# A change to a kernel

A Trainium2 kernel in Tile for eight cores. Each change is traced through the code before it is run; then its result is given, and at the end why.

## The inputs

From the reference program:

~~~python
kernel_name = 'mk_recurrent_d1_jaxref_r8_3e0b0f'
~~~

The reference program's inputs, by name, type and shape, before any split over the cores:

~~~text
L0_attn_x: bfloat16 [8, 512, 128]
L0_attn_Wq: bfloat16 [128, 128]
L0_attn_Wk: bfloat16 [128, 128]
L0_attn_Wv: bfloat16 [128, 128]
L0_attn_Wo: bfloat16 [128, 128]
L0_attn_compressibility: bfloat16 [16, 1, 1]
L0_attn_phase_threshold: bfloat16 [16, 1, 1]
L0_ffn_norm1_w: bfloat16 [128]
L0_ffn_norm2_w: bfloat16 [128]
L0_ffn_wq: bfloat16 [128, 128]
L0_ffn_wk: bfloat16 [128, 128]
L0_ffn_wv: bfloat16 [128, 128]
L0_ffn_wo: bfloat16 [128, 128]
L0_ffn_router_w: bfloat16 [128, 8]
L0_ffn_sh_gate: bfloat16 [128, 256]
L0_ffn_sh_up: bfloat16 [128, 256]
L0_ffn_sh_down: bfloat16 [256, 128]
L0_ffn_e_gate: bfloat16 [8, 128, 256]
L0_ffn_e_up: bfloat16 [8, 128, 256]
L0_ffn_e_down: bfloat16 [8, 256, 128]
~~~

## The kernel

This version passes the check below.

~~~python
import numpy as np
import ml_dtypes
import concourse.bass as bass
import concourse.tile as tile
from concourse import mybir
F32 = mybir.dt.float32
BF = mybir.dt.bfloat16
F16 = mybir.dt.float16
AF = mybir.ActivationFunctionType
OP = mybir.AluOpType
AX = mybir.AxisListType
RSQ8 = 8.0**-0.5
SHIFT = -141.0
LIM_MAX = 127000.0
LIM_MEAN = 1100.0
def input_shard_spec():
    return {"L0_attn_x": (("core_a", "core_b", "hbm"), None, None)}
def _consts():
    p = np.arange(128)
    ident = np.eye(128, dtype=np.float32)
    causal = np.where(p[:, None] <= p[None, :], 0.0, -1e30).astype(np.float32)
    oneB = np.stack([(p % 4 == 3) & (p % 32 < 8), SHIFT * (p % 32 == 3)], axis=1).astype(np.float32)
    maskA = (((p[:, None] % 32) // 16 == np.arange(2)[None, :]) & (p[:, None] % 16 < 8)).astype(np.float32)
    oneA = (((p[:, None] % 32) // 16 == np.arange(2)[None, :]) & (p[:, None] % 16 == 8)).astype(np.float32)
    iota = np.tile(np.arange(8, dtype=np.float32)[None, :], (128, 1))
    selA = np.zeros((16, 2, 128), np.float32)
    for g in range(2):
        for pp in range(128):
            selA[4 * (pp // 32) + 2 * g + (pp % 32) // 16, g, pp] = 1.0
    rowA = np.stack([p % 16 < 8, p % 16 == 8] * 2, axis=1)
    f32 = np.concatenate([oneB, maskA, oneA, iota, rowA, ident], axis=1).astype(np.float32)
    selE = np.zeros((128, 8, 128), np.float32)
    for e in range(8):
        selE[e, e, :] = 1.0
    hsel = (4 * (p // 32) + p % 4)[:, None] == np.arange(16)[None, :]
    bf = np.concatenate([ident, causal, causal, hsel], axis=1)
    b16 = ml_dtypes.bfloat16
    return f32, selA.reshape(16, 256), bf.astype(b16), selE.reshape(128, 1024).astype(b16)
def kernel(tc, ins, outs):
    nc = tc.nc
    out = outs[0]
    cf_np, sA_np, cb_np, sE_np = _consts()
    cf_d = nc.inline_tensor(cf_np, name="consts_f")
    sA_d = nc.inline_tensor(sA_np, name="consts_sa")
    cb_d = nc.inline_tensor(cb_np, name="consts_b")
    sE_d = nc.inline_tensor(sE_np, name="consts_se")
    I = {k[3:]: v[tuple(slice(None) for _ in v.shape)] for k, v in ins.items()}
    with (
        tc.sbuf_pool(name="cst", bufs=1) as cst,
        tc.sbuf_pool(name="wrk", bufs=2) as wrk,
        tc.psum_pool(name="pss", bufs=3) as pss,
        tc.psum_pool(name="psa", bufs=1) as psa,
    ):
        def sb(name, shape, dt=F32):
            return cst.tile(list(shape), dt, name=name)
        def ps2(dt=F32):
            return pss.tile([128, 2, 512 if dt == F32 else 1024], dt, tag="s", name="s")
        def bankof(tag, shape=(128, 512), dt=F32):
            return psa.tile(list(shape), dt, tag=tag, name=tag)
        x = sb("x", [128, 4, 128], BF)
        nc.sync.dma_start(out=x[:], in_=I["attn_x"][0].rearrange("(p t) d -> p t d", t=4))
        cb = sb("cb", cb_np.shape, BF)
        nc.scalar.dma_start(out=cb[:], in_=cb_d[:, :])
        wA = sb("wA", [128, 4, 128], BF)
        small = sb("small", [128, 4], BF)
        nc.scalar.dma_start(out=small[0:16, 2:3], in_=I["attn_compressibility"].rearrange("h a b -> h (a b)"))
        nc.sync.dma_start(out=wA[:, 0, :], in_=I["attn_Wq"][:, :])
        nc.scalar.dma_start(out=small[0:16, 3:4], in_=I["attn_phase_threshold"].rearrange("h a b -> h (a b)"))
        nc.sync.dma_start(out=wA[:, 1, :], in_=I["attn_Wk"][:, :])
        nc.scalar.preload_act_table_set("natural_log_exp_and_others")
        selA = sb("selA", [16, 256])
        nc.sync.dma_start(out=selA[:], in_=sA_d[:, :])
        cf = sb("cf", cf_np.shape)
        nc.sync.dma_start(out=cf[:], in_=cf_d[:, :])
        wB = sb("wB", [128, 4, 128], BF)
        nc.gpsimd.dma_start(out=wA[:, 2, :], in_=I["attn_Wv"][:, :])
        nc.gpsimd.dma_start(out=wB[:, 0, :], in_=I["ffn_wq"][:, :])
        nc.sync.dma_start(out=wB[:, 1, :], in_=I["ffn_wk"][:, :])
        nc.sync.dma_start(out=small[:, 0:1], in_=I["ffn_norm1_w"].unsqueeze(1))
        nc.sync.dma_start(out=wB[:, 2, :], in_=I["ffn_wv"][:, :])
        nc.sync.dma_start(out=wA[:, 3, :], in_=I["attn_Wo"][:, :])
        nc.sync.dma_start(out=wB[:, 3, :], in_=I["ffn_wo"][:, :])
        nc.sync.dma_start(out=small[:, 1:2], in_=I["ffn_norm2_w"].unsqueeze(1))
        rw = sb("rw", [128, 8], BF)
        nc.sync.dma_start(out=rw[:], in_=I["ffn_router_w"][:, :])
        selE = sb("selE", [128, 1024], BF)
        nc.sync.dma_start(out=selE[:], in_=sE_d[:, :])
        gw = sb("gw", [128, 9, 256], BF)
        uw = sb("uw", [128, 9, 256], BF)
        dw = sb("dw", [128, 9, 2, 128], BF)
        nc.sync.dma_start(out=gw[:, 8, :], in_=I["ffn_sh_gate"][:, :])
        nc.sync.dma_start(out=uw[:, 8, :], in_=I["ffn_sh_up"][:, :])
        nc.sync.dma_start(out=dw[:, 8], in_=I["ffn_sh_down"].rearrange("(f p) d -> p f d", p=128))
        oneB, qshift, maskA, oneA, iota = cf[:, 0:1], cf[:, 1:2], cf[:, 2:4], cf[:, 4:6], cf[:, 6:14]
        rowA, identf = cf[:, 14:18], cf[:, 18:146]
        identb, causal, hsel = cb[:, 0:128], cb[:, 128:384], cb[:, 384:400]
        zero = sb("zero", [128, 512], BF)
        nc.gpsimd.memset(zero[:].bitcast(F32), 0.0)
        cT = sb("cT", [128, 256], BF)
        nc.gpsimd.memset(cT[:].bitcast(F32), 0.0)
        mhalf = sb("mhalf", [128, 2])
        nc.gpsimd.memset(mhalf[:], -0.5)
        wqA = sb("wqA", [128, 2, 128], BF)
        wkA = sb("wkA", [128, 2, 128], BF)
        nc.gpsimd.memset(wqA[:].bitcast(F32), 0.0)
        nc.gpsimd.memset(wkA[:].bitcast(F32), 0.0)
        qkB = sb("qkB", [128, 2, 4, 512], BF)
        wqk = sb("wqk", [128, 2, 4, 8, 4], BF)
        vA = sb("vA", [128, 16, 2, 96], BF)
        vB = sb("vB", [128, 16, 2, 96], F16)
        for v in (vA, vB):
            nc.gpsimd.memset(v[:, :, :, 16:48].bitcast(F32), 0.0)
            for mh in range(2):
                nc.gpsimd.memset(v[:, :, mh, :].rearrange("p a (m c) -> p a m c", c=48)[:, :, :, 8:16], 1.0)
        prologue = tc.manual_schedule()
        prologue.__enter__()
        st = sb("st", [128, 4, 6])
        mv = sb("mv", [128, 4, 2])
        for t in range(4):
            nc.vector.bn_stats(st[:, t, :], x[:, t, :])
        for t in range(4):
            nc.vector.bn_aggr(mv[:, t, :], st[:, t, :])
        vv = sb("vv", [128, 2, 4])
        nc.vector.tensor_scalar(vv[:, 0, :], mv[:, :, 1], 1e-5, None, op0=OP.add)
        nc.vector.tensor_scalar(vv[:, 1, :], mv[:, :, 1], 1.0 + 1e-6, 1e-11, op0=OP.mult, op1=OP.add)
        lv, rr, sv = sb("lv", [128, 2, 4]), sb("rr", [128, 2, 4]), sb("sv", [16, 8])
        nc.scalar.activation(lv[:], vv[:], AF.Ln)
        nc.scalar.activation(sv[:, 0:1], small[0:16, 2:3], AF.Abs)
        nc.scalar.activation(rr[:], lv[:], AF.Exp, scale=-0.5)
        nc.scalar.activation(sv[:, 1:2], sv[:, 0:1], AF.Exp, scale=-1.0)
        nc.scalar.activation(sv[:, 2:3], sv[:, 1:2], AF.Ln, bias=1.0)
        rA, rB = rr[:, 0, :], rr[:, 1, :]
        xn = sb("xn", [128, 4, 128], BF)
        hn = sb("hn", [128, 4, 128])
        xn32 = sb("xn32", [128, 4, 128])
        def xn_op(t):
            nc.vector.tensor_scalar(xn[:, t, :], x[:, t, :], mv[:, t, 0:1], rA[:, t : t + 1], op0=OP.subtract, op1=OP.mult)
        xn_op(0)
        xn_op(1)
        nc.vector.tensor_scalar(sv[:, 3:4], small[0:16, 2:3], 0.0, 1e-6, op0=OP.max, op1=OP.add)
        nc.vector.tensor_tensor(sv[:, 4:5], sv[:, 2:3], sv[:, 3:4], op=OP.add)
        xn_op(2)
        nc.vector.reciprocal(sv[:, 5:6], sv[:, 4:5])
        xn_op(3)
        nc.vector.tensor_scalar(sv[:, 6:7], sv[:, 5:6], RSQ8, None, op0=OP.mult)
        nc.vector.scalar_tensor_tensor(sv[:, 7:8], small[0:16, 3:4], -1.0, sv[:, 5:6], op0=OP.mult, op1=OP.mult)
        for t in range(4):
            nc.vector.tensor_scalar(hn[:, t, :], x[:, t, :], mv[:, t, 0:1], rB[:, t : t + 1], op0=OP.subtract, op1=OP.mult)
        idle = bankof("accA")
        def warm(*cols, dst=idle):
            for n in cols:
                nc.tensor.matmul(dst[:, 0:n], lhsT=zero[:, 0:128], rhs=zero[:, 0:n], start=True, stop=True)
        warm(512, 512, 512)
        ptw = ps2(BF)
        for n in range(2):
            warm(*((), (512,))[n])
            nc.tensor.transpose(ptw[:, 0, 128 * n : 128 * n + 128], wA[:, n, :], identb)
        for n, dst in enumerate((wqA, wkA)):
            src = ptw[:, 0, 128 * n : 128 * n + 128].rearrange("p (i g c) -> p g i c", i=4, g=2)
            for g in range(2):
                d = dst[:, g, :].rearrange("p (c s) -> p c s", s=16)[:, :, 0:8]
                nc.scalar.activation(d, src[:, g].rearrange("p i (b d) -> p i b d", b=2), AF.Copy)
        pxt = ps2(BF)
        for t in range(4):
            warm(*((512, 512), (), (512,), (128,))[t])
            nc.tensor.transpose(pxt[:, 0, 128 * t : 128 * t + 128], xn[:, t, :], identb)
        xT = sb("xT", [128, 512], BF)
        nc.scalar.activation(xT[:].rearrange("c (p t) -> c t p", t=4), pxt[:, 0, 0:512].rearrange("c (t p) -> c t p", t=4), AF.Copy)
        psc = ps2()
        for g in range(2):
            nc.tensor.matmul(psc[:, 0, 2 * g : 2 * g + 2], lhsT=selA[:, 128 * g : 128 * g + 128], rhs=sv[:, 6:8], start=True, stop=True)
        warm(512, 384)
        sbA = sb("sbA", [128, 4])
        nc.vector.tensor_tensor(sbA[:], psc[:, 0, 0:4], rowA, op=OP.mult)
        nc.scalar.preload_act_table_set("sigmoid_and_others")
        nrm = sb("nrm", [128, 2])
        nc.gpsimd.tensor_copy(nrm[:, 0:1], small[:, 0:1])
        for n in range(2):
            nc.gpsimd.tensor_copy(wqk[:, n], wB[:, n, :].rearrange("p (i m d) -> p i d m", i=4, m=4))
        nc.gpsimd.tensor_copy(qkB[:, 0].rearrange("p m q -> p (m q)"), qshift.broadcast_to([128, 2048]))
        nc.gpsimd.tensor_copy(qkB[:, 1].rearrange("p m q -> p (m q)"), oneB.broadcast_to([128, 2048]))
        prologue.__exit__(None, None, None)
        qA = sb("qA", [128, 2, 512], BF)
        kA = sb("kA", [128, 4, 512], BF)
        def projA_q(g):
            pq = bankof("accB")[:]
            nc.tensor.matmul(pq, lhsT=wqA[:, g, :], rhs=xT[:], start=True, stop=True)
            nc.vector.tensor_scalar(qA[:, g, :], pq, sbA[:, 2 * g : 2 * g + 1], sbA[:, 2 * g + 1 : 2 * g + 2], op0=OP.mult, op1=OP.add)
        def projA_k(g):
            pk = ps2()[:, 0, :] if g == 0 else bankof("accA")[:]
            nc.tensor.matmul(pk, lhsT=wkA[:, g, :], rhs=xT[:], start=True, stop=True)
            for b in range(2):
                if g == 0:
                    nc.scalar.activation(kA[:, b, :], pk, AF.Identity, bias=oneA[:, b : b + 1], scale=maskA[:, b : b + 1])
                else:
                    nc.vector.tensor_scalar(kA[:, 2 + b, :], pk, maskA[:, b : b + 1], oneA[:, b : b + 1], op0=OP.mult, op1=OP.add)
        wvo = sb("wvo", [128, 2, 128], BF)
        hT = sb("hT", [128, 512], BF)
        hL = sb("hL", [128, 512], BF)
        qk2 = sb("qk2", [128, 2, 2, 512], BF)
        def wv_prep(tag):
            ptv = bankof(tag, (128, 1024), BF)
            for n in range(2):
                nc.tensor.transpose(ptv[:, 128 * n : 128 * n + 128], wA[:, 2 + n, :], identb)
            nc.vector.tensor_copy(wvo[:].rearrange("p n c -> p (n c)"), ptv[:, 0:256])
        def h_prep(tag):
            pht = bankof(tag)
            for t in range(4):
                nc.tensor.transpose(pht[:, 128 * t : 128 * t + 128], hn[:, t, :], identf)
            nc.vector.tensor_scalar(hT[:], pht[:], nrm[:, 0:1], None, op0=OP.mult)
            nc.vector.scalar_tensor_tensor(hL[:], pht[:], nrm[:, 0:1], hT[:], op0=OP.mult, op1=OP.subtract)
        def vproj(dst, parts, w, tag):
            pv = bankof(tag)
            for t in range(4):
                for n, lhs in enumerate(parts):
                    nc.tensor.matmul(pv[:, 128 * t : 128 * t + 128], lhsT=lhs[:, 128 * t : 128 * t + 128], rhs=w, start=n == 0, stop=n == len(parts) - 1)
            src = pv[:].rearrange("p (a h m c) -> p a h m c", a=16, h=2, m=2)
            for mh in range(2):
                d = dst[:, :, mh, :].rearrange("p a (m c) -> p a m c", c=48)[:, :, :, 0:8]
                nc.vector.tensor_copy(d, src[:, :, mh])
        def projB(n, tag):
            pq = bankof(tag)
            w = wqk[:, n].rearrange("p i d m -> p (i d m)")
            nc.tensor.matmul(pq[:], lhsT=w, rhs=hT[:], start=True, stop=False)
            nc.tensor.matmul(pq[:], lhsT=w, rhs=hL[:], start=False, stop=True)
            if n == 0:
                nc.vector.tensor_copy(qk2[:, n, 0, :], pq[:])
            else:
                nc.vector.tensor_scalar(qk2[:, n, 0, :], pq[:], 1.0, 0.0, op0=OP.mult, op1=OP.add, accum_out=gd[:, 0:1])
            nc.gpsimd.tensor_tensor(sq[:, n, :], qk2[:, n, 0, :], qk2[:, n, 0, :], op=OP.mult)
            nc.vector.tensor_tensor(qk2[:, n, 1, :], pq[:], qk2[:, n, 0, :], op=OP.subtract)
            scr = tc.dram_tile([2, 128, 512], BF, name=f"scr{n}")
            nc.sync.dma_start(out=scr.rearrange("a p q -> p a q"), in_=qk2[:, n])
            scrs[n] = scr
        scrs = {}
        def spread():
            for n in range(2):
                for r, part in enumerate(((0, 0, 1), (0, 1, 0))[n]):
                    dst = qkB[:].rearrange("(j r) n m q -> j r n (m q)", r=4)[:, r, n]
                    nc.sync.dma_start(out=dst, in_=scrs[n][part].rearrange("(j m) q -> j (m q)", m=4))
        def expert_loads():
            for h in range(2):
                es = slice(4 * h, 4 * h + 4)
                nc.sync.dma_start(out=gw[:, es, :], in_=I["ffn_e_gate"][es].rearrange("e d f -> d e f"))
                nc.sync.dma_start(out=uw[:, es, :], in_=I["ffn_e_up"][es].rearrange("e d f -> d e f"))
                nc.sync.dma_start(
                    out=dw[:, es].rearrange("p e f d -> p (e f) d"),
                    in_=I["ffn_e_down"][es].rearrange("e (f p) d -> p (e f) d", p=128),
                )
        sq = sb("sq", [128, 2, 512], BF)
        gd = sb("gd", [128, 1])
        km = sb("km", [128, 1], BF)
        gh = sb("gh", [16, 8])
        flag = sb("flag", [1, 1], mybir.dt.int32)
        def guard_norms(n):
            if n == 0:
                nc.vector.scalar_tensor_tensor(km[:], gd[:], 512.0**-2, gd[:], op0=OP.mult, op1=OP.mult)
            pn = bankof(("accB", "accA")[n])
            nc.tensor.matmul(pn[0:16, :], lhsT=hsel, rhs=sq[:, n, :], start=True, stop=True)
            nc.vector.reduce_max(gh[:, n : n + 1], pn[0:16], axis=AX.X)
        def guard_sums():
            pm = bankof("accB")
            nc.tensor.matmul(pm[0:16, 0:1], lhsT=hsel, rhs=km[:], start=True, stop=True)
            nc.vector.scalar_tensor_tensor(gh[:, 2:3], pm[0:16, 0:1], LIM_MAX / LIM_MEAN, gh[:, 1:2], op0=OP.mult, op1=OP.max)
            nc.vector.tensor_tensor(gh[:, 3:4], gh[:, 2:3], gh[:, 0:1], op=OP.mult)
            nc.vector.tensor_scalar(gh[:, 4:5], gh[:, 3:4], LIM_MAX, None, op0=OP.is_gt)
        def guard_flag():
            pf = bankof("accB")
            nc.tensor.matmul(pf[0:1, 0:1], lhsT=gh[:, 4:5], rhs=gh[:, 4:5], start=True, stop=True)
            nc.vector.tensor_copy(flag[:], pf[0:1, 0:1])
        def guard():
            eng = (mybir.EngineType.PE, mybir.EngineType.DVE, mybir.EngineType.SP)
            bad = nc.values_load(flag[0:1, 0:1], engines=eng, min_val=0, max_val=16)
            with tc.If(bad > 0):
                Mx = sb("Mx", [128, 4, 4, 4])
                for m in range(4):
                    for qt in range(4):
                        for p in range(2):
                            ps = ps2()
                            for j in range(2):
                                r = slice(32 * (2 * p + j), 32 * (2 * p + j) + 32)
                                nc.tensor.matmul(ps[:, j, :], lhsT=qkB[r, 0, m, 128 * qt : 128 * qt + 128], rhs=qkB[r, 1, m, :], start=True, stop=True)
                            nc.vector.reduce_max(Mx[:, qt, m, 2 * p : 2 * p + 2], ps[:], axis=AX.X)
                Mb = sb("Mb", [128, 2, 4, 16], BF)
                mv_ = Mx[:].rearrange("p t m i -> p t (m i)")
                nc.vector.tensor_scalar(mv_, mv_, -1.0, SHIFT, op0=OP.mult, op1=OP.add)
                nc.vector.tensor_copy(Mb[:, 0], mv_)
                nc.vector.tensor_tensor(Mb[:, 1], mv_, Mb[:, 0], op=OP.subtract)
                Mt = sb("Mt", [16, 2, 512], BF)
                for n in range(2):
                    pt = ps2(BF)
                    for qt in range(4):
                        nc.tensor.transpose(pt[0:16, 0, 128 * qt : 128 * qt + 128], Mb[:, n, qt, :], identb)
                    nc.vector.tensor_copy(Mt[:, n, :], pt[0:16, 0, 0:512])
                for n in range(2):
                    for m in range(4):
                        nc.sync.dma_start(out=qkB[:].rearrange("(i s) n m q -> i s n m q", s=32)[:, 3 + 4 * n, 0, m, :], in_=Mt[4 * m : 4 * m + 4, n, :])
        acc = {}
        def bank(key, tag):
            if key not in acc:
                acc[key] = bankof(tag)
            return acc[key]
        def vsl(v, kt, i, m):
            return v[:, kt * 4 + i, m // 2, 32 * (m % 2) : 32 * (m % 2) + 32]
        def s_B(hf, m, kp, p):
            ps = ps2()
            for k in range(2):
                kt = 2 * kp + k
                for j in range(2):
                    i = 2 * p + j
                    r = slice(32 * i, 32 * i + 32)
                    nc.tensor.matmul(ps[:, j, 256 * k : 256 * k + 256], lhsT=qkB[r, 1, m, 128 * kt : 128 * kt + 128], rhs=qkB[r, 0, m, 256 * hf : 256 * hf + 256], start=True, stop=True)
            return ps
        def act_B(hf, m, kp, p, ps):
            P = wrk.tile([128, 2, 2, 256], BF, tag="PB", name="PB", bufs=5)
            nc.scalar.activation(P[:].rearrange("p a b c -> p (a b c)"), ps[:].rearrange("p a b -> p (a b)"), AF.Exp, scale=RSQ8)
            return P
        def av_B(hf, m, kp, Ps):
            X = bank(("B", hf), "accB")
            for k in range(2):
                kt = 2 * kp + k
                first, last = (m % 2 == 0 and kt == 0), (m % 2 == 1 and kt == 3)
                for i in range(4):
                    nc.tensor.matmul(X[32 * i : 32 * i + 32, 256 * (m // 2) : 256 * (m // 2) + 256], lhsT=vsl(vB, kt, i, m), rhs=Ps[i // 2][:, i % 2, k, :], start=first, stop=last, skip_group_check=True)
        A_N = (512, 512, 256)
        A_D = (128, 256, 128)
        A_P = (((0, 0, 0, 512),), ((3, 0, 384, 128), (1, 128, 128, 384)), ((2, 0, 256, 256),))
        def s_A(m, p, kind):
            ps = ps2()
            for kt, c, q0, nq in A_P[kind]:
                for j in range(2):
                    i = 2 * p + j
                    r = slice(32 * i, 32 * i + 32)
                    nc.tensor.matmul(ps[:, j, c : c + nq], lhsT=kA[r, m, 128 * kt : 128 * kt + 128], rhs=qA[r, m // 2, q0 : q0 + nq], start=c == 0, stop=False, skip_group_check=True)
            nd = A_D[kind]
            for j in range(2):
                nc.tensor.matmul(ps[:, j, 0:nd], lhsT=identb, rhs=causal[:, 0:nd], start=False, stop=True, skip_group_check=True)
            return ps
        def act_A(m, p, kind, ps):
            n = A_N[kind]
            T = wrk.tile([128, 2, 256 if n == 256 else 512], F32, tag=f"T{n}", name="T", bufs=4 if n == 256 else 11)
            nc.scalar.activation(T[:, :, 0:n], ps[:, :, 0:n], AF.Sigmoid, scale=2.0)
            return T
        pool_n = (4, 5, 10, 11, 16, 17, 22, 23)
        def dve_A(m, p, kind, T, pool):
            n = A_N[kind]
            P = wrk.tile([128, 2, 512], BF, tag="PA", name="PA", bufs=11)
            if pool:
                U = wrk.tile([128, 2, 256], F32, tag="U", name="U", bufs=1)
                nc.gpsimd.tensor_tensor(U[:], T[:], T[:], op=OP.mult)
                nc.gpsimd.tensor_tensor(P[:, :, 0:n], U[:], T[:], op=OP.subtract)
            else:
                nc.vector.scalar_tensor_tensor(P[:, :, 0:n], T[:, :, 0:n], -1.0, T[:, :, 0:n], op0=OP.add, op1=OP.mult)
            return P
        def av_A(m, p, kind, P):
            X = bank(("A", m // 2), "accA")
            for kt, c, q0, nq in A_P[kind]:
                first = m % 2 == 0 and kt == 0
                last = m % 2 == 1 and kt == 2
                for j in range(2):
                    i = 2 * p + j
                    nc.tensor.matmul(X[32 * i : 32 * i + 32, q0 : q0 + nq], lhsT=vsl(vA, kt, i, m), rhs=P[:, j, c : c + nq], start=first, stop=last, skip_group_check=True)
        ZA = sb("ZA", [128, 16, 32], F16)
        sA = sb("sA", [128, 512])
        def finish_A(mh):
            X = bank(("A", mh), "accA")
            TX = wrk.tile([128, 16, 2, 16], F32, tag="TX", name="TX", bufs=2)
            nc.vector.transpose(TX[:].rearrange("p a b c -> p (a b c)"), X[:])
            rd = wrk.tile([128, 16, 2], F32, tag="rd", name="rd", bufs=2)
            nc.vector.tensor_scalar(rd[:], TX[:, :, :, 8], -2.5e-7, None, op0=OP.add)
            nc.vector.reciprocal(rd[:], rd[:])
            zz = ZA[:].rearrange("p a (h m d) -> p a h m d", h=2, m=2)[:, :, mh]
            nc.vector.tensor_tensor(zz, TX[:, :, :, 0:8], rd[:].unsqueeze(3).broadcast_to([128, 16, 2, 8]), op=OP.mult)
        ctxA = sb("ctxA", [128, 512], F16)
        def ctx_A():
            nc.vector.transpose(ctxA[:], ZA[:].rearrange("p a b -> p (a b)"))
        def post_A():
            cv = ctxA[:].rearrange("c (p t) -> c t p", t=4)
            pa = bankof("accA")
            for t in range(4):
                nc.tensor.matmul(pa[:, 128 * t : 128 * t + 128], lhsT=cv[:, t, :], rhs=wvo[:, 1, :], start=True, stop=True)
            nc.vector.tensor_copy(sA[:], pa[:])
        X2 = sb("X2", [128, 512])
        h2b = sb("h2b", [128, 512], BF)
        xe = sb("xe", [128, 8, 256], BF)
        cw = sb("cw", [128, 2, 8])
        def chain(hf):
            def pb(dt=F32):
                return bankof(("accA", "accB")[hf], (128, 512) if dt == F32 else (128, 1024), dt)[:]
            def w(name, shape, dt=F32):
                return wrk.tile(list(shape), dt, tag=name, name=name, bufs=2)
            hs = slice(256 * hf, 256 * hf + 256)
            cs = [slice(256 * hf + 128 * t, 256 * hf + 128 * t + 128) for t in range(2)]
            ctx, X = w("ctxB", [128, 256], F16), bank(("B", hf), "accB")
            TX = w("TXB", [128, 2, 8, 2, 16])
            nc.vector.transpose(TX[:].rearrange("p h a b c -> p (h a b c)"), X[:])
            rd = w("rdB", [128, 2, 8, 2])
            nc.vector.reciprocal(rd[:], TX[:, :, :, :, 8])
            Z = w("ZB", [128, 8, 32], F16)
            for mh in range(2):
                zz = Z[:].rearrange("p a (h m d) -> p a h m d", h=2, m=2)[:, :, mh]
                nc.vector.tensor_tensor(zz, TX[:, mh, :, :, 0:8], rd[:, mh].unsqueeze(3).broadcast_to([128, 8, 2, 8]), op=OP.mult)
            nc.vector.transpose(ctx[:], Z[:].rearrange("p a b -> p (a b)"))
            yield
            px = pb()
            for t in range(2):
                nc.tensor.matmul(px[:, 128 * t : 128 * t + 128], lhsT=ctx[:, 128 * t : 128 * t + 128], rhs=wB[:, 3, :], start=True, stop=True)
            nc.vector.tensor_tensor(X2[:, hs], px[:, 0:256], xn32[:].rearrange("p t d -> p (t d)")[:, hs], op=OP.add)
            ms, junk, r2 = w("ms", [128, 2]), w("junk", [128, 256]), w("r2", [128, 2])
            for t in range(2):
                jt = junk[:, 128 * t : 128 * t + 128]
                if hf == 0:
                    nc.vector.scalar_tensor_tensor(jt, X2[:, cs[t]], 1.0 / 128, X2[:, cs[t]], op0=OP.mult, op1=OP.mult, accum_out=ms[:, t : t + 1])
                else:
                    nc.scalar.activation(jt, X2[:, cs[t]], AF.Square, scale=128.0**-0.5, accum_out=ms[:, t : t + 1])
            if hf == 1:
                yield
            nc.vector.tensor_scalar(ms[:], ms[:], 1e-6, None, op0=OP.add)
            nc.gpsimd.tensor_tensor(r2[:], ms[:], mhalf[:], op=OP.pow)
            yield
            h2 = w("h2", [128, 256])
            for t in range(2):
                c = slice(128 * t, 128 * t + 128)
                nc.vector.tensor_scalar(h2[:, c], X2[:, cs[t]], r2[:, t : t + 1], None, op0=OP.mult)
            yield
            ph2 = pb()
            for t in range(2):
                c = slice(128 * t, 128 * t + 128)
                nc.tensor.transpose(ph2[:, c], h2[:, c], identf)
            h2l = w("h2l", [128, 256], BF)
            nc.vector.tensor_scalar(h2b[:, hs], ph2[:, 0:256], nrm[:, 1:2], None, op0=OP.mult)
            nc.vector.scalar_tensor_tensor(h2l[:], ph2[:, 0:256], nrm[:, 1:2], h2b[:, hs], op0=OP.mult, op1=OP.subtract)
            yield
            pl = pb()[:, 0:16].rearrange("p (t e) -> p t e", t=2)
            for t in range(2):
                nc.tensor.matmul(pl[:, t, :], lhsT=h2b[:, cs[t]], rhs=rw[:], start=True, stop=False)
                nc.tensor.matmul(pl[:, t, :], lhsT=h2l[:, 128 * t : 128 * t + 128], rhs=rw[:], start=False, stop=True)
            lg, mx, ix = w("lg", [128, 2, 8]), w("mx", [128, 2, 8]), w("ix", [128, 2, 8], mybir.dt.uint32)
            nc.vector.tensor_copy(lg[:], pl)
            for t in range(2):
                nc.vector.max(mx[:, t, :], lg[:, t, :])
            ee, th = w("ee", [128, 2, 8]), w("th", [128, 2, 8])
            nc.vector.tensor_tensor(ee[:], mx[:], mx[:, :, 0:1].broadcast_to([128, 2, 8]), op=OP.subtract)
            yield
            nc.scalar.activation(th[:], ee[:], AF.Tanh, scale=0.5)
            for t in range(2):
                nc.vector.max_index(ix[:, t, :], mx[:, t, :], lg[:, t, :])
            ixf = w("ixf", [128, 2, 2])
            nc.vector.tensor_copy(ixf[:], ix[:, :, 0:2])
            oh = w("oh", [128, 2, 2, 8])
            io = iota.unsqueeze(1).broadcast_to([128, 2, 8])
            for k in range(2):
                nc.vector.tensor_tensor(oh[:, k], io, ixf[:, :, k : k + 1].broadcast_to([128, 2, 8]), op=OP.is_equal)
            yield
            om, sm, dd, u = w("om", [128, 2, 8]), w("sm", [128, 2]), w("dd", [128, 2]), w("u", [128, 2])
            nc.vector.tensor_scalar(om[:], th[:], -1.0, 1.0, op0=OP.mult, op1=OP.add)
            nc.vector.reciprocal(om[:], om[:])
            if hf == 1:
                yield
            nc.vector.scalar_tensor_tensor(om[:], th[:], 1.0, om[:], op0=OP.add, op1=OP.mult)
            nc.vector.reduce_sum(sm[:], om[:], axis=AX.X)
            if hf == 1:
                yield
            nc.vector.reciprocal(sm[:], sm[:])
            nc.vector.scalar_tensor_tensor(dd[:], om[:, :, 1], -1.0, sm[:], op0=OP.add, op1=OP.mult)
            yield
            nc.scalar.activation(u[:], dd[:], AF.Tanh, scale=-0.5)
            yield
            w12 = w("w12", [128, 2, 2])
            nc.vector.tensor_scalar(w12[:, :, 0], u[:], 0.5, 0.5, op0=OP.mult, op1=OP.add)
            nc.vector.tensor_scalar(w12[:, :, 1], u[:], -0.5, 0.5, op0=OP.mult, op1=OP.add)
            for k in range(2):
                nc.vector.tensor_tensor(oh[:, k], oh[:, k], w12[:, :, k : k + 1].broadcast_to([128, 2, 8]), op=OP.mult)
            if hf == 1:
                yield
                nc.vector.tensor_tensor(cw[:], oh[:, 0], oh[:, 1], op=OP.add)
                return
            cmb = w("cmb", [128, 2, 8], BF)
            nc.vector.tensor_tensor(cmb[:], oh[:, 0], oh[:, 1], op=OP.add)
            yield
            pct = pb(BF)
            for t in range(2):
                nc.tensor.transpose(pct[0:8, 128 * t : 128 * t + 128], cmb[:, t, :], identb)
            nc.vector.tensor_copy(cT[0:8, :], pct[0:8, 0:256])
            for g in range(4):
                yield
                pc = pb()
                for k in range(2):
                    e = 2 * g + k
                    nc.tensor.matmul(pc[:, 256 * k : 256 * k + 256], lhsT=selE[:, 128 * e : 128 * e + 128], rhs=cT[:], start=True, stop=True)
                pcv = pc.rearrange("p (b n) -> p b n", b=2)
                nc.vector.tensor_tensor(xe[:, 2 * g : 2 * g + 2, :], pcv, h2b[:, hs].unsqueeze(1).broadcast_to([128, 2, 256]), op=OP.mult)
        every = [sb(f"every{h}", [128, 8, 256], BF) for h in range(2)]
        mine = [sb(f"mine{h}", [128, 256], BF) for h in range(2)]
        eorder = [8] + list(range(8)) + list(range(9))
        xf = x[:].rearrange("p t d -> p (t d)")
        ov = out.rearrange("r (p t) d -> p r t d", t=4)
        units = []
        units += [("A", m, p, kind) for m in range(4) for kind in range(3) for p in range(2)]
        for g in range(2):
            units += [("B", g, m, kp, p) for m in range(4) for kp in range(2) for p in range(2)]
        with tc.manual_schedule():
            projA_q(0)
            projA_k(0)
            warm(512, 512)
            h_prep("accA")
            todo = {}
            def at(step, f, *a):
                todo.setdefault(step, []).append((f, a))
            def pool_misc():
                nc.gpsimd.tensor_copy(nrm[:, 1:2], small[:, 1:2])
                for t in range(4):
                    nc.gpsimd.tensor_scalar(xn32[:, t, :], x[:, t, :], mv[:, t, 0:1], rA[:, t : t + 1], op0=OP.subtract, op1=OP.mult)
            ch = [chain(0), chain(1)]
            def step_chain(hf):
                next(ch[hf], None)
            def stt(n):
                state["P", n] = dve_A(*units[n][1:], state.pop(("T", n)), n in pool_n)
            def flush_A(n0):
                for n in (n0, n0 + 1):
                    av_A(*units[n][1:], state.pop(("P", n)))
            at(30, pool_misc)
            at(-1, lambda: s_of(2))
            at(-1, projB, 0, "accB")
            at(1, projB, 1, "accA")
            at(1, spread)
            at(3, projA_q, 1)
            at(5, projA_k, 1)
            at(7, vproj, vB, (hT, hL), wB[:, 2, :], "accB")
            at(8, wv_prep, "accA")
            at(9, guard_norms, 0)
            at(10, guard_norms, 1)
            at(11, guard_sums)
            at(12, vproj, vA, (xT,), wvo[:, 0, :], "accA")
            at(13, guard_flag)
            dve_n = [n for n in range(24) if n not in pool_n]
            for n, stp in zip(dve_n, (13, 14, 15, 16, 18, 19, 20, 22, 23, 24, 25, 26, 28, 29, 31, 32)):
                at(stp, stt, n)
            for n in pool_n:
                at(n + 1, stt, n)
            at(14, guard)
            at(14, expert_loads)
            for k, stp in enumerate((17, 19, 19, 22, 25, 25, 28, 31, 31, 34, 37, 37)):
                at(stp, flush_A, 2 * k)
            for n in range(13, 17):
                at(n, lambda: warm(512, dst=bank("idle", "accB")))
            at(26, finish_A, 0)
            at(38, finish_A, 1)
            at(50, lambda: warm(512, 512, dst=bankof("accA")))
            at(54, lambda: warm(480, dst=ps2()[:, 0, :]))
            for stp in (41, 43, 45, 46, 47, 49, 49, 51, 51, 52, 53, 54):
                at(stp, step_chain, 0)
            at(39, ctx_A)
            at(44, post_A)
            state = {}
            def s_of(n):
                if n < len(units) and n not in state:
                    u = units[n]
                    state[n] = (s_A if u[0] == "A" else s_B)(*u[1:])
            s_of(0)
            s_of(1)
            for f, a in todo.pop(-1):
                f(*a)
            for n in range(len(units)):
                s_of(n + 2)
                u = units[n]
                if u[0] == "A":
                    state["T", n] = act_A(*u[1:], state.pop(n))
                else:
                    state["P", n] = act_B(*u[1:], state.pop(n))
                    if u[4]:
                        at(n + 1, av_B, *u[1:4], (state.pop(("P", n - 1)), state.pop(("P", n))))
                for f, a in sorted(todo.pop(n, []), key=lambda z: z[0] is not av_B):
                    f(*a)
            with tc.collective(replica_groups=[list(range(8))], shared_outs=[every[0][:], every[1][:]], sems=2) as cc:
                def down(hf, py, hh, e, first, last):
                    for f in range(2):
                        for tt in range(2):
                            nc.tensor.matmul(py[:, 128 * tt : 128 * tt + 128], lhsT=hh[:, 256 * f + 128 * tt : 256 * f + 128 * tt + 128], rhs=dw[:, e, f, :], start=first and f == 0 and tt == 0, stop=last and f == 1, skip_group_check=True)
                def final(hf, fin):
                    hs = slice(256 * hf, 256 * hf + 256)
                    gg = wrk.tile([128, 256], F32, tag="gg", name="gg")
                    parts = (slice(0, 256),) if hf == 0 else (slice(0, 128), slice(128, 256))
                    eng = (nc.gpsimd, nc.vector)[hf]
                    for c in parts:
                        nc.scalar.activation(gg[:, c], fin[:, c], AF.Silu)
                    for c in parts:
                        eng.tensor_tensor(gg[:, c], gg[:, c], sA[:, hs][:, c], op=OP.mult)
                    for c in parts:
                        eng.tensor_tensor(mine[hf][:, c], gg[:, c], xf[:, hs][:, c], op=OP.add)
                    cc.remote_dma_broadcast_einops(every[hf][:], mine[hf][:], remote_sem=cc.sems[hf], repeat="R p f -> S p R f")
                def half_row():
                    return wrk.tile([128, 2, 2, 256], BF, tag="PB", name="yb", bufs=5)[:, 0, 0, :]
                fin1, fin1b = (wrk.tile([128, 2, 512], F32, tag="T512", name=f"fin1{c}", bufs=11)[:, 0, 0:256] for c in "ab")
                fin1c = half_row()
                def gu(k):
                    hf, n, e = k // 9, k % 9, eorder[k]
                    hs = slice(256 * hf, 256 * hf + 256)
                    pr = ps2()
                    pg, pu = pr[:, 0, :], pr[:, 1, :]
                    src = xe[:, e, :] if e < 8 and hf == 0 else h2b[:, hs]
                    for f in range(2):
                        nc.tensor.matmul(pg[:, 256 * f : 256 * f + 256], lhsT=gw[:, e, 128 * f : 128 * f + 128], rhs=h2b[:, hs], start=True, stop=True)
                    for f in range(2):
                        nc.tensor.matmul(pu[:, 256 * f : 256 * f + 256], lhsT=uw[:, e, 128 * f : 128 * f + 128], rhs=src, start=True, stop=True)
                    sg = wrk.tile([128, 512], BF, tag="sg", name="sg", bufs=4)
                    nc.scalar.activation(sg[:], pg, AF.Silu)
                    return pu, sg
                def mul(k, pu, sg):
                    hh = wrk.tile([128, 512], BF, tag="hh", name="hh", bufs=5)
                    if k in (0, 1, 4, 7, 10):
                        ub = wrk.tile([128, 2, 256], F32, tag="T256", name="ub", bufs=4)[:].rearrange("p a b -> p (a b)")
                        nc.scalar.activation(ub, pu, AF.Copy)
                        nc.gpsimd.tensor_tensor(hh[:], ub, sg[:], op=OP.mult)
                        return hh
                    nc.vector.tensor_tensor(hh[:], pu, sg[:], op=OP.mult)
                    return hh
                py0 = bankof("accA")
                def dn(k, hh):
                    hf, n, e = k // 9, k % 9, eorder[k]
                    if hf == 0:
                        if n == 8:
                            nc.tensor.matmul(py0[:, 0:256], lhsT=identf, rhs=X2[:, 0:256], start=False, stop=False, skip_group_check=True)
                        down(0, py0, hh, e, n == 0, n == 8)
                        if n == 8:
                            final(0, py0)
                        return
                    if n == 8:
                        down(1, y1(), hh, e, False, False)
                        gather(ysl[6])
                        gather(ysl[7], True)
                        final(1, y1())
                        return
                    py = ps2()[:, 0, :] if n == 7 else bankof("accB" if n % 2 == 0 else "accA")
                    down(1, py, hh, e, True, True)
                    if n in (0, 3):
                        prev = X2[:, 256:512] if n == 0 else fin1[:]
                        for t in range(2):
                            c = slice(128 * t, 128 * t + 128)
                            nc.vector.scalar_tensor_tensor(fin1[:, c], py[:, c], cw[:, t, e : e + 1], prev[:, c], op0=OP.mult, op1=OP.add)
                    else:
                        ys = half_row() if n > 4 else wrk.tile([128, 256], F32, tag="ys", name="ys", bufs=3)
                        ysl[n] = ys
                        if n == 6:
                            t2 = [a.rearrange("p (t d) -> p t d", t=2) for a in (ys, py[:, 0:256])]
                            nc.vector.tensor_tensor(t2[0], t2[1], cw[:, :, e : e + 1].broadcast_to([128, 2, 128]), op=OP.mult)
                        else:
                            for t in range(2):
                                c = slice(128 * t, 128 * t + 128)
                                nc.scalar.activation(ys[:, c], py[:, c], AF.Copy, scale=cw[:, t, e : e + 1])
                        if n == 2:
                            nc.gpsimd.tensor_tensor(fin1b[:], ysl[1][:], ys[:], op=OP.add)
                        elif n == 4:
                            nc.gpsimd.tensor_tensor(fin1c[:], fin1b[:], ys[:], op=OP.add)
                    if n == 5:
                        gather(fin1, lhs=identf)
                    elif n == 7:
                        gather(ysl[5])
                        gather(fin1c)
                ysl = {}
                def y1():
                    if "y1" not in acc:
                        acc["y1"] = ps2()[:, 0, :]
                    return acc["y1"]
                def gather(src, last=False, lhs=identb):
                    first = "y1" not in acc
                    nc.tensor.matmul(y1()[:, 0:256], lhsT=lhs, rhs=src[:], start=first, stop=last, skip_group_check=True)
                for k in sorted(todo):
                    for f, a in todo[k]:
                        f(*a)
                live, hhs = {0: gu(0)}, {}
                step_chain(1)
                chain_at = {2: 1, 3: 1, 4: 1, 7: 1, 8: 1}
                for k in range(18 + 3):
                    for n in (k, k + 1) if k in (2, 3) else (k,):
                        if n < 18 and n not in live and n not in hhs:
                            live[n] = gu(n)
                    if k == 11:
                        step_chain(1)
                    if 0 <= k - 3 < 18:
                        dn(k - 3, hhs.pop(k - 3))
                    for _ in range(chain_at.get(k, 0)):
                        step_chain(1)
                    if k in (0, 2):
                        step_chain(0)
                    if k < 18:
                        hhs[k] = mul(k, *live.pop(k))
                    for _ in range({5: 1, 8: 1, 9: 2, 11: 2}.get(k, 0)):
                        step_chain(1)
                for hf in range(2):
                    cc.wait_inc(cc.sems[hf], 16, acquire=[every[hf][:]])
                    for q in range(2):
                        (nc.sync, nc.scalar)[q].dma_start(out=ov[:, 4 * q : 4 * q + 4, 2 * hf : 2 * hf + 2, :], in_=every[hf][:, 4 * q : 4 * q + 4, :].rearrange("p r (t d) -> p r t d", t=2))
~~~

## The check

Each version is built for the chip and then run in the instruction-level simulator with its race detector on. The run must end, and the outputs must be finite and agree with the reference within bounds. A version can fail by a data race, a semaphore race, a deadlock, NaN or inf, wrong values, a read of memory that it has not written, or a refusal by the build. The simulator fills memory that was never written with NaN and refuses most reads of bytes that still belong to an earlier tile. Tile gives a tile its slot at its first write; tiles of one tag take their slots in the order in which the code first writes them, while other ready work may be reordered; a deadlock over slots is found when the kernel is built.

## Change 1, to the kernel above

~~~diff
--- before.py
+++ after.py
@@ -533,13 +533,13 @@
             at(11, guard_sums)
             at(12, vproj, vA, (xT,), wvo[:, 0, :], "accA")
             at(13, guard_flag)
+            at(13, guard)
+            at(13, expert_loads)
             dve_n = [n for n in range(24) if n not in pool_n]
             for n, stp in zip(dve_n, (13, 14, 15, 16, 18, 19, 20, 22, 23, 24, 25, 26, 28, 29, 31, 32)):
                 at(stp, stt, n)
             for n in pool_n:
                 at(n + 1, stt, n)
-            at(14, guard)
-            at(14, expert_loads)
             for k, stp in enumerate((17, 19, 19, 22, 25, 25, 28, 31, 31, 34, 37, 37)):
                 at(stp, flush_A, 2 * k)
             for n in range(13, 17):
~~~

### Trace

1. The diff has one hunk in two places. `at(13, guard)` and `at(13, expert_loads)` are added after `at(13, guard_flag)`, and the two matching `at(14, ...)` lines go. Touched by position only: the `flag` read on PE, DVE and SP, the If body (tag "s" PSUM tiles, `Mx`, `Mb`, `Mt`, `qkB`), and SP loads into `gw`, `uw`, `dw`. No shape, tag or semaphore line changes.

2. New order at n=13. The loop runs `s_of(15)`, then `act_A` of unit 13, then the list. The sort key is False only for `av_B`, and none is at 13, so insertion order holds: `guard_flag`, `guard`, `expert_loads`, `stt(0)`, `warm` on the "idle" bank. At n=14 only `stt(1)` and a warm remain. Formerly the guard followed `stt(0)`, one warm, `s_of(16)`, `act_A` of 14 and `stt(1)`.

3. Is `flag` written before it is loaded? `nc.vector.tensor_copy(flag[:], pf[0:1, 0:1])` is the last line of `guard_flag`, registered before `guard` in the same list. `values_load` on PE and SP thus has a recorded producer on DVE, and Tile places the wait on it. The gap is shorter, so PE and SP stall; that costs time only.

4. Do the flag's own inputs precede it? `guard_norms` run at 9 and 10, `guard_sums` at 11. `gh[:, 4:5]` comes from `guard_sums` on DVE, and the `pf` matmul on PE reads it at 13. None of these moved.

5. Can the If body run out of "s" slots? The pool has `bufs=3`. At 13, units 14 and 15 hold two slots, because `s_of(14)` ran at 12 and `s_of(15)` just before, and their activations come later in program order. Unit 13's slot is freed by `act_A` of 13, already issued. All 32 score tiles and both transpose tiles of the body cycle through that one free slot, each reduced or copied by DVE before the next. Slots come from a free pool, so a live neighbour is not demanded. Before the change the same picture held with 15 and 16 live.

6. Does `act_A` of 13 itself depend on something now behind the guard? It takes a T512 tile, `bufs` 11. The 512-wide units up to 13 are 0, 1, 2, 3, 6, 7, 8, 9, 12, 13: ten tiles. The tenth needs no release. Unit 14 is the eleventh; unit 15 is the twelfth and needs T of unit 0, released by `stt(0)`, which now sits behind the guard on DVE but still before unit 15's activation at n=15. The guard waits on activation 13 only, so no circle forms.

7. Does `s_of(15)`, ahead of the guard on PE, need anything late? It needs the slot of unit 12, freed by `act_A` of 12, whose T tile is the ninth. T256 units 4, 5, 10 and 11 fill exactly four slots by step 11, so that tag does not block either. Pool squares for 10 and 11 ran at 11 and 12.

8. Bank accB: `pf` is written and copied out, then the "idle" tile is first written by the warm at 13, after the guard. The body uses only `ps2`, so accB is untouched inside it. The warm's write waits for the copy that released `pf`.

9. `qkB` contents: the body reads `qkB[r, 0, m, ...]` and `qkB[r, 1, m, ...]`, filled by the prologue `tensor_copy` lines on Pool and by the `spread` DMAs registered at step 1, all earlier in program order. The body's writes of rows 3 and 7 on the SP queue come before `s_B`, whose first call is `s_of(24)` at n=22. Tile orders that read after the DMAs in either position. The mask and statistics values therefore match the former version.

10. `expert_loads` stays after the guard on SP. It fills experts 0–7 of `gw`, `uw`, `dw`; the earlier loads went to index 8, and first readers are in `gu` and `down`, far later. These tiles have one slot in `cst` and no earlier tile under them, so starting a step sooner overlaps no reader.

11. Engines outside the guard: ACT and Pool do not branch. Activations 14 and beyond wait on scores already issued or on PE after the branch. The branch waits on DVE's flag and, if taken, on activation 13. No wait points backwards.

12. Weighing: the riskiest new placement is the body's score tiles with units 14 and 15 live and `stt(0)` behind them; it closes by `act_A` of 13 being issued already with only ten T512 tiles used of `bufs=... else 11`. Nothing was found that alters a value or an ordering. Forecast: the version should pass, with only timing moved.

Verdict before the run: it passes the check (chance of passing: 93 in 100).

### Result

The version deadlocked.

~~~text
concourse.bass_interp.DeadlockException: Deadlock detected!
Tile T_673 (needed by I-674, InstActivation from kernel.py::342) is waiting for a slot of tag 'T512' of pool 'wrk' (bufs=11); all of that tag's slots are held by T_304, T_313, T_334, T_341, T_375, T_388, T_406, T_417, T_456, T_476, T_663.
Tile s_495 (needed by I-493, BassTileConditionalBlock from kernel.py::274) is waiting for a slot of tag 's' (without tag= or offset=, a tile's tag is its name) of pool 'pss' (bufs=3); only 1 of that tag's slots is held (by s_469), but this control-flow block can't start until as many are free as its body uses.
If the tiles on a line above must be live at the same time, raise bufs= for their tag or give some of them another tag.
Core 0, ins I-648, InstDMACopy from kernel.py::244 deadlocked waiting for instruction I-493, BassTileConditionalBlock from kernel.py::274 to start in instruction I-648
Core 0, ins I-649, InstDMACopy from kernel.py::245 deadlocked waiting for instruction I-648, InstDMACopy from kernel.py::244 to start in instruction I-649
Core 0, ins I-650, InstDMACopy from kernel.py::246 deadlocked waiting for instruction I-649, InstDMACopy from kernel.py::245 to start in instruction I-650
Core 0, ins I-651, InstDMACopy from kernel.py::244 deadlocked waiting for instruction I-650, InstDMACopy from kernel.py::246 to start in instruction I-651
Core 0, ins I-652, InstDMACopy from kernel.py::245 deadlocked waiting for instruction I-651, InstDMACopy from kernel.py::244 to start in instruction I-652
Core 0, ins I-653, InstDMACopy from kernel.py::246 deadlocked waiting for instruction I-652, InstDMACopy from kernel.py::245 to start in instruction I-653
Core 0, ins I-655, InstTensorScalarPtr from kernel.py::353 deadlocked waiting for instruction I-493, BassTileConditionalBlock from kernel.py::274 to start in instruction I-655
[cut]
~~~

## Trying a fix

The conditional block I-493 starts only when as many slots of tag `s` are free as its body uses, and s_469 holds one. T_673 lacks a `T512` slot, all 11 being held. The 512-wide units are 0-3, 6-9, 12-15, so the twelfth tile is unit 15's; `s_of(15)` at n=13 precedes the guard, so s_469 is likely its score tile. Its activation needs the T of unit 0, released by `stt(0)`, likely I-655, which waits for I-493. Registering `at(13, guard)` before the `stt` loop closed this circle. The message is cut after I-655. A repair can put `stt(0)` ahead of the guard. Registering both moved calls after the loops does so, keeps them at 13 and needs no larger `bufs`. The T256 activations of units 4, 5, 10 and 11 are already issued.

~~~diff
--- before.py
+++ after.py
@@ -534,6 +534,4 @@
             at(12, vproj, vA, (xT,), wvo[:, 0, :], "accA")
             at(13, guard_flag)
-            at(13, guard)
-            at(13, expert_loads)
             dve_n = [n for n in range(24) if n not in pool_n]
             for n, stp in zip(dve_n, (13, 14, 15, 16, 18, 19, 20, 22, 23, 24, 25, 26, 28, 29, 31, 32)):
@@ -541,4 +539,6 @@
             for n in pool_n:
                 at(n + 1, stt, n)
+            at(13, guard)
+            at(13, expert_loads)
             for k, stp in enumerate((17, 19, 19, 22, 25, 25, 28, 31, 31, 34, 37, 37)):
                 at(stp, flush_A, 2 * k)
~~~

Step 13 becomes `guard_flag`, `stt(0)`, `guard`, `expert_loads`, warm. `stt(0)` frees a `T512` slot, so activations 14 and 15 can run and empty tag `s` before the block. Its PA tile is the fifth of 11, after those of units 4, 5, 10 and 11. The next `T512` demand, unit 18, has its scores issued at n=16, behind the guard. No space is added. The remaining risk is another wait that the first deadlock hid; none was found. Chance of passing: 94 in 100.

The patched version passed the check.

The run confirms that putting `stt(0)` ahead of the guard ends the deadlock; the message names no units, so that s_469 and T_673 belong to unit 15 and that I-655 is `stt(0)` is read from the eleven held tiles, the tile numbers and the line numbers. The patched version was not run on a chip. For the check this is a cure, with no larger `bufs`. It gives up only the guard's place ahead of `stt(0)`, and the guard stays at step 13. Registering `stt(0)` between `guard_flag` and `guard` gives the same order.

## Why change 1 failed

The rule that decides the case comes from the message: a conditional block "can't start until as many are free as its body uses". The body's `ps2()` tiles use all three "s" slots, so one live score tile holds the block back, and so does whatever its reader waits for.

In the passing kernel `stt(0)` and `stt(1)` precede the guard. Units 15 and 16 are then live, but 15 gets unit 0's slot, and 16 takes a T256 slot that Pool frees.

On a chip. The build stops while the instructions are being ordered, so no program exists and nothing reaches a chip.

The trace in hindsight. Step 5 is the error: "Slots come from a free pool, so a live neighbour is not demanded." It assumed that the body's tiles could take turns in one free slot, as in straight-line code. Tile schedules an If as a discrete unit, and the body's `ps2()` calls ask for the whole `bufs=3`; that should have raised the question of what must be free at its start.

Step 6 held the other half: unit 15's activation needs the T tile of unit 0, "released by `stt(0)`, which now sits behind the guard on DVE". It then closed on "The guard waits on activation 13 only, so no circle forms", which is false: the guard also waits for the activations of units 14 and 15 to free their score tiles. Step 5's "Before the change the same picture held" missed that `stt(0)` then stood ahead of the guard. The patched version restores that one order and passes.

Step 11's "if taken, on activation 13" and "No wait points backwards" fail for the same reason, and step 12 rests on them. Step 11's "Activations 14 and beyond wait on scores already issued or on PE after the branch" also leaves out the T512 slot that unit 15's activation needs. The tile counts in steps 6 and 7 are right.

To carry over. When a Tile `If` moves, treat all the slots its body uses as needed at its start. Where the tiles still live there leave too few slots of a tag free for the body, check that the readers that must free them need nothing, directly or through other waits, that an engine issues after the block.
